# A change to a kernel

A Trainium2 kernel in raw Bass. Each change is traced through the code before it is run; then its result is given, and at the end why.

## The reference

~~~python
import numpy as np
import jax
import jax.numpy as jnp
def _softmax(x, axis=-1):
    return jax.nn.softmax(x, axis=axis)
def _gelu(x):
    return jax.nn.gelu(x, approximate=True)
def _silu(x):
    return jax.nn.silu(x)
def _sigmoid(x):
    return jax.nn.sigmoid(x)
def _layernorm(x, axis=-1, eps=1e-5):
    m = jnp.mean(x, axis=axis, keepdims=True)
    v = jnp.var(x, axis=axis, keepdims=True)
    return (x - m) / jnp.sqrt(v + eps)
def _scatter_add(tgt, idx, src, axis=0):
    return tgt.at[idx].add(src)
def _segment_sum(src, seg, n):
    return jax.ops.segment_sum(src, seg, n)
kernel_name = 'mk_conv_preact_d1_conv_nchw64_8447ec'
def setup_inputs(seed: int = 0):
    np.random.seed(seed)
    _w = jnp.asarray
    def _rec_inputs():
        import jax
        import jax.numpy as jnp
        _gk = jax.random.key(seed)
        x = -0.0009438 + 1 * jax.random.normal(jax.random.fold_in(_gk, 1), (2, 64, 96, 96), jnp.float32)
        return x
    x = _rec_inputs()
    def _L0_conv_setup():
        import jax, jax.numpy as jnp
        import numpy as np
        C = 64
        def conv1x1(x, w, b):
            return jnp.einsum('bchw,oc->bohw', x, w) + b[None, :, None, None]
        key = jax.random.key(seed)
        ks = jax.random.split(key, 7)
        B, H, W = (2, 96, 96)
        s = 1.0 / np.sqrt(C)
        return {'frame': jax.random.normal(ks[0], (B, C, H, W), dtype=jnp.float32), 'theta_w': jax.random.uniform(ks[1], (C, C), jnp.float32, -s, s), 'theta_b': jax.random.uniform(ks[2], (C,), jnp.float32, -s, s), 'phi_w': jax.random.uniform(ks[3], (C, C), jnp.float32, -s, s), 'phi_b': jax.random.uniform(ks[4], (C,), jnp.float32, -s, s), 'W_w': jax.random.uniform(ks[5], (C, C), jnp.float32, -s, s), 'W_b': jax.random.uniform(ks[6], (C,), jnp.float32, -s, s)}
    _L0_conv_all = _L0_conv_setup()
    _L0_conv_in = {k: v for k, v in _L0_conv_all.items() if k in ('theta_w', 'theta_b', 'phi_w', 'phi_b', 'W_w', 'W_b', )}
    del _L0_conv_all
    return {
        "x": x,
        "L0_conv_theta_w": _L0_conv_in["theta_w"],
        "L0_conv_theta_b": _L0_conv_in["theta_b"],
        "L0_conv_phi_w": _L0_conv_in["phi_w"],
        "L0_conv_phi_b": _L0_conv_in["phi_b"],
        "L0_conv_W_w": _L0_conv_in["W_w"],
        "L0_conv_W_b": _L0_conv_in["W_b"],
    }
def reference(x, L0_conv_theta_w, L0_conv_theta_b, L0_conv_phi_w, L0_conv_phi_b, L0_conv_W_w, L0_conv_W_b):
    import jax
    import jax.numpy as jnp
    def _L0_conv_ref(frame, theta_w, theta_b, phi_w, phi_b, W_w, W_b):
        import jax, jax.numpy as jnp
        import numpy as np
        C = 64
        def conv1x1(x, w, b):
            return jnp.einsum('bchw,oc->bohw', x, w) + b[None, :, None, None]
        B, Cc, H, Wd = frame.shape
        N = H * Wd
        x = conv1x1(frame, theta_w, theta_b).reshape(B, Cc, N).transpose(0, 2, 1)
        y = conv1x1(frame, phi_w, phi_b).reshape(B, Cc, N)
        scores = jnp.einsum('bnc,bcm->bnm', x, y)
        attn = jax.nn.softmax(scores, axis=1)
        z = jnp.einsum('bnm,bnc->bmc', attn.transpose(0, 2, 1).transpose(0, 2, 1), x)
        z = jnp.einsum('bnm,bmc->bnc', attn, x)
        z = z.transpose(0, 2, 1).reshape(B, Cc, H, Wd)
        return conv1x1(z, W_w, W_b)
    def _gn(v, G=32, eps=1e-5):
        B_, C_, H_, W_ = v.shape
        g = v.reshape(B_, G, C_ // G, H_, W_)
        m = jnp.mean(g, axis=(2, 3, 4), keepdims=True)
        s = jnp.var(g, axis=(2, 3, 4), keepdims=True)
        return ((g - m) / jnp.sqrt(s + eps)).reshape(v.shape)
    def _ln_c(v, eps=1e-6):
        m = jnp.mean(v, axis=1, keepdims=True)
        s = jnp.var(v, axis=1, keepdims=True)
        return (v - m) / jnp.sqrt(s + eps)
    def _ln_t(v, eps=1e-5):
        m = jnp.mean(v, axis=-1, keepdims=True)
        s = jnp.var(v, axis=-1, keepdims=True)
        return (v - m) / jnp.sqrt(s + eps)
    def _to_tokens(v):
        B_, C_, H_, W_ = v.shape
        return v.reshape(B_, C_, H_ * W_).transpose(0, 2, 1)
    def _from_tokens(t, like):
        B_, C_, H_, W_ = like.shape
        return t.transpose(0, 2, 1).reshape(B_, C_, H_, W_)
    x = x + _L0_conv_ref(_gn(x), L0_conv_theta_w, L0_conv_theta_b, L0_conv_phi_w, L0_conv_phi_b, L0_conv_W_w, L0_conv_W_b)
    return x
_drawn_inputs = setup_inputs
def setup_inputs(seed=0):
    import zlib
    import numpy as np
    out = dict(_drawn_inputs(seed))
    spreads = {}
    factors = {}
    for name, (base, spread) in spreads.items():
        noise = np.random.default_rng([zlib.crc32(name.encode()), seed]).standard_normal(out[name].shape)
        drawn = base * np.exp(spread * noise) if base else spread * noise
        out[name] = jnp.asarray(drawn.astype(out[name].dtype))
    for name, factor in factors.items():
        out[name] = (out[name] * factor).astype(out[name].dtype)
    return out
~~~

## The kernel

This version passes the check below. Lines that stand in the diff are not repeated here, as marked.

~~~python
from contextlib import ExitStack
# ... lines 2 to 8 stand in the diff
NORM_GROUPS = 32
NORM_EPS = 1e-5
P = 128
HALF = 512
CHUNK = 2 * HALF
# ... lines 14 to 28 stand in the diff
    UNITS = NCH * G
    GROUPS = N // (P * G)
    TG = B * GROUPS
    GM = G * P
    OWN = GM // 2
    SWAP = GROUPS - 1
    LAST = TG * NCH - 1
    TAIL = TG * NCH - LOW_LAG
    assert C * 2 == P and N % CHUNK == 0 and N % GM == 0 and B == 2
    assert UNITS % RING == 0
    with ExitStack() as ctx:
        def sb(name, shape, dt=F32):
            return ctx.enter_context(nc.sbuf_tensor(name, shape, dt))
        def sem(name):
            return ctx.enter_context(nc.semaphore(name))
        probs = sb("probs", [P, SLOTS, G, CHUNK])
        raw = sb("raw", [P, NCH, HALF])
        acc = sb("acc", [P, NCH, HALF])
        v_scaled = sb("v_scaled", [P, 2, NCH, G, C])
        y = sb("y", [P, 2, GM])
# ... lines 49 to 56 stand in the diff
        made_weights = sb("made_weights", [P, 3 * C + 1])
        A_T, WX_T, v_bias = (made_weights[:, i * C:(i + 1) * C] for i in range(3))
        y_b = made_weights[:, 3 * C:3 * C + 1]
        first_weights = sb("first_weights", [P, 2 * C])
        neg_max = sb("neg_max", [P, 2, UNITS])
        chunk_sum = sb("chunk_sum", [P, 2, UNITS])
        neg_max_all = sb("neg_max_all", [P, G])
        max_diff = sb("max_diff", [P, UNITS])
        correction = sb("correction", [P, UNITS])
        corrected_sum = sb("corrected_sum", [P, UNITS])
        total = sb("total", [P, G])
        inv_total = sb("inv_total", [P, G])
        factor = sb("factor", [P, NCH, G])
        bn = sb("bn", [P, NCH, 6])
        half_stat = sb("half_stat", [P, B, 2])
        mean = sb("mean", [P, B])
# ... lines 73 to 83 stand in the diff
        warm_ready = sem("warm_ready")
        wide_loaded = sem("wide_loaded")
        narrow_loaded = sem("narrow_loaded")
        x0_loaded = [sem(f"x0_loaded{k}") for k in range(len(LOADS))]
        x_group_loaded = [sem(f"x_group_loaded{k}") for k in range(2)]
        stage_loaded = sem("stage_loaded")
        raw_loaded = [sem(f"raw_loaded{j}") for j in range(NCH)]
        out_stored = [sem(f"out_stored{j}") for j in range(NCH)]
        table_ready = sem("table_ready")
# ... lines 93 to 98 stand in the diff
        second_made = sem("second_made")
        spread_full = sem("spread_full")
# ... lines 101 to 107 stand in the diff
        group_ready = sem("group_ready")
        row0_full = sem("row0_full")
        row1_full = sem("row1_full")
        yv_read = sem("yv_read")
        y_copied = [sem(f"y_copied{k}") for k in range(2)]
        scores_made = sem("scores_made")
        max_taken = sem("max_taken")
        probs_made = sem("probs_made")
        dve_step = sem("dve_step")
        diff_made = sem("diff_made")
        correction_made = sem("correction_made")
        factor_made = sem("factor_made")
        v_made = sem("v_made")
        z_done = sem("z_done")
        added = sem("added")
        low_added = sem("low_added")
        x_halves = x.rearrange("b c (h j n) -> b h c j n", h=2, n=HALF)
        out_halves = out.rearrange("b c (h j n) -> b h c j n", h=2, n=HALF)
        V_PIECES = ((0, 1), (1, 3), (3, NCH))
        v_piece_at = {j0: i for i, (j0, _) in enumerate(V_PIECES)}
        LINKS = 4
        filled = []
        filled.append(("first y",))
        filled.append(("yv", 0))
        for t in range(TG):
            for j in range(NCH):
                for b in range(G):
                    filled.append(("scores", t, G * j + b))
                if j == PREPARE and t < TG - 1:
                    filled.append(("yv", t + 1))
                if t == SWAP and j == 0:
                    filled.append(("mean", 1))
                if t == SWAP and j == 1:
                    filled.append(("variance", 1))
        position = {what: i for i, what in enumerate(filled)}
        def slot(*what):
            return position[what] % RING
        def place(c):
            return c // NCH, c % NCH
        def z_place(c, row):
            if c < TAIL:
                return zbank[:, c % 2, :]
            return ring[:, (len(filled) + c - TAIL) % RING, row * HALF:(row + 1) * HALF]
        def turns(turn):
            for t in range(TG + 1):
                turn(t)
        block = ctx.enter_context(nc.Block())
        @block.sync
        def _(sp):
            for k, (j0, j1) in enumerate(LOADS):
                sp.dma_start(raw[0:C, j0:j1, :], x_halves[0, 0, :, j0:j1, :]).then_inc(x0_loaded[k], 16)
            def load_group(batch, t, parity):
                m0 = (t - batch * GROUPS) * GM
# ... lines 161 to 172 stand in the diff
            def load_stage(n):
                for h in range(2):
                    sp.dma_start(stage[h * C:(h + 1) * C, :], x_halves[1, h, :, n % NCH, :]
                                 ).then_inc(stage_loaded, 16)
            def store(c):
                group, j = place(c)
                sp.wait_ge(added, c + 1)
                for h in range(2):
                    sp.dma_start(out_halves[group // GROUPS, h, :, j, :],
                                 acc[h * C:(h + 1) * C, j, :]).then_inc(out_stored[j], 16)
            def load_raw(j):
                sp.wait_ge(scores_made, UNITS * SWAP + G * j + G)
                for h in range(2):
# ... lines 186 to 194 stand in the diff
                        if n:
                            sp.wait_ge(bn_taken, NCH + n)
                        load_stage(n)
                        if n == PREPARE + 1:
                            copy_y(t + 1)
                for j in range(NCH):
                    if t == SWAP:
                        load_raw(j)
                    if j == PREPARE and t < TG - 1 and t != SWAP - 1:
                        copy_y(t + 1)
                    if GROUPS <= t < GROUPS + 2:
                        c = NCH * t + j - ADD_LAG
                        if c // NCH == SWAP:
                            store(c)
            turns(turn)
            for c in range(LAST - NCH + 1, LAST + 1):
                store(c)
            for j in range(NCH):
                sp.wait_ge(out_stored[j], 32 * B)
        @block.tensor
        def _(pe):
            def wait_slot(*what):
                if position[what] < RING:
                    return
# ... lines 219 to 230 stand in the diff
                place_in = slot("scores", t, k)
                if b == 0:
                    if t == GROUPS:
                        pe.wait_ge(raw_loaded[j], 32)
# ... lines 235 to 246 stand in the diff
                last.then_inc(scores_made, 1)
            def second_product(row, c, b, first, final):
                group, j = place(c)
                rows = slice(row * C, (row + 1) * C)
                for h in range(2):
                    last = nc.tensor.matmul(
                        z_place(c, row)[h * C:(h + 1) * C, :], v_scaled[rows, group % 2, j, b, :],
                        probs[rows, c % SLOTS, b, h * HALF:(h + 1) * HALF], start=first, stop=final)
                return last
            def second_products(t, j, between):
                low, up = NCH * t + j - LOW_LAG, NCH * t + j - UP_LAG
                has_low, has_up = 0 <= low <= LAST, up >= 0
                if has_low:
                    group, at = place(low)
                    if at in v_piece_at:
                        pe.wait_ge(v_made, len(V_PIECES) * group + v_piece_at[at] + 1)
                    if low >= 2 and t < TG:
                        pe.wait_ge(added, low - 1)
                    if t == TG:
                        n = low - TAIL
                        if n < RING:
                            held = filled[len(filled) - RING + n]
                            pe.wait_ge(probs_made, UNITS * held[1] + held[2] + 1)
                        else:
                            pe.wait_ge(added, low - RING + 1)
                for b in range(G):
                    if has_low:
                        last = second_product(0, low, b, b == 0, low >= TAIL and b == G - 1)
                    if has_up:
                        if b == 0 and up < TAIL:
                            pe.wait_ge(z_done, NCH * t + j - LOW_LAG)
                        last = second_product(1, up, b, up >= TAIL and b == 0, b == G - 1)
                    if b == G - 2:
                        between()
                last.then_inc(z_done, 1)
# ... lines 282 to 297 stand in the diff
                        last = nc.tensor.matmul(ring[half * C:(half + 1) * C, 1, b * C:(b + 1) * C],
                                                x_group[0:C, 0, m0:m0 + C], first_weights[0:C, C:2 * C],
                                                start=True, stop=True)
                last.then_inc(first_v_full, 1)
            def make_yv(t, place_in):
                parity = t % 2
                pe.wait_ge(group_ready, t)
                for b in (0, 2, 1):
                    r = b // 2
                    rows = slice(r * C, (r + 1) * C)
                    for half in range(2):
                        m0 = b * P + half * C
                        last = nc.tensor.matmul(
                            ring[half * C:(half + 1) * C, place_in, V_AT + b * V_STEP:V_AT + b * V_STEP + C],
                            x_group[rows, parity, m0:m0 + C], WX_T[rows, :], start=True, stop=True)
                last_of_row = [None, None]
                for half in range(2):
                    for third in range(3):
                        r = min(third, 1)
                        rows = slice(r * C, (r + 1) * C)
                        m0 = half * OWN + third * C
                        at = Y_AT + third * Y_STEP
                        last_of_row[r] = nc.tensor.matmul(
                            ring[half * C:(half + 1) * C, place_in, at:at + C],
                            A_T[rows, :], x_group[rows, parity, m0:m0 + C], start=True, stop=True)
                last_of_row[0].then_inc(row0_full, 1)
                last_of_row[1].then_inc(row1_full, 1)
            def make_means(batch, place_in):
                stat = half_stat[:, batch, 0:1]
                nc.tensor.matmul(ring[:, place_in, HALF:HALF + 1], norm_spread_sb, stat, start=True, stop=True
                                 ).then_inc(spread_full, 1)
                nc.tensor.matmul(ring[:, place_in, 0:1], norm_mean_sb, stat, start=True, stop=True
                                 ).then_inc(mean_full, 1)
# ... lines 331 to 344 stand in the diff
            nc.tensor.matmul(ring[:, 1, 0:C], phi2_sb, theta2_sb[:, 0:C], start=True, stop=True)
            nc.tensor.matmul(ring[:, 1, C:2 * C], theta2_sb, W_T_sb, start=True, stop=True)
# ... lines 347 to 352 stand in the diff
                    if t < TG:
                        for k in range(G * j, G * j + G):
                            scores(t, k)
                    def between():
                        if j == PREPARE and t < TG - 1:
                            wait_slot("yv", t + 1)
                            make_yv(t + 1, slot("yv", t + 1))
                        if t == SWAP and j == 0:
                            wait_slot("mean", 1)
                            pe.wait_ge(half_stat_made, 2)
                            make_means(1, slot("mean", 1))
                        if t == SWAP and j == 1:
                            wait_slot("variance", 1)
                            pe.wait_ge(second_made, 2)
                            make_variance(1, slot("variance", 1))
                    if NCH * t + j >= LOW_LAG:
                        second_products(t, j, between)
                    else:
                        between()
            turns(turn)
            for j in range(NCH, NCH + UP_LAG - NCH):
                second_products(TG, j, lambda: None)
        @block.scalar
        def _(act):
            for k, (j0, j1) in enumerate(LOADS):
# ... lines 378 to 384 stand in the diff
                if t == TG:
                    return
                for j in range(NCH):
                    if NCH * t + j >= SLOTS:
                        act.wait_ge(z_done, NCH * t + j - SLOTS + UP_LAG - LOW_LAG + 1)
                    for b in range(G):
                        k = G * j + b
                        act.wait_ge(max_taken, UNITS * t + k + 1)
                        nc.scalar.activation(probs[:, (NCH * t + j) % SLOTS, b, :],
# ... lines 394 to 399 stand in the diff
        @block.vector
        def _(dve):
            stat_steps = [0]
            def stat_link(ins):
                stat_steps[0] += 1
                ins.then_inc(stat_step, 1)
                dve.wait_ge(stat_step, stat_steps[0])
            def aggregate(batch):
                dve.wait_ge(bn_taken, NCH * (batch + 1))
                nc.vector.bn_aggr(half_stat[:, batch, :], bn[:, :, :].rearrange("p j s -> p (j s)")
                                  ).then_inc(half_stat_made, 1)
            def second_moment(batch, slot):
                spread = ring[:, slot, HALF:HALF + 1]
                dve.wait_ge(spread_full, batch + 1)
                nc.vector.scalar_tensor_tensor(second[:, batch:batch + 1], spread, spread,
                                               half_stat[:, batch, 1:2], ALU.mult, ALU.add).then_inc(second_made, 1)
                dve.wait_ge(mean_full, batch + 1)
# ... lines 417 to 451 stand in the diff
                    nc.vector.tensor_scalar(y[:, parity, 0:OWN].rearrange("p (i n) -> p i n", i=3), y_made,
                                            y_b, scale, ALU.add, ALU.mult).then_inc(yv_read, 1)
                if t > 0:
                    dve.wait_ge(v_made, len(V_PIECES) * t)
                nc.vector.tensor_tensor(v[:, parity, :, :], v_parts,
                                        v_bias.unsqueeze(1).to_broadcast([P, G, C]), ALU.add).then_inc(yv_read, 1)
            def add_low_z(c):
                dve.wait_ge(z_done, c + 1)
                at = place(c)[1]
                nc.vector.tensor_tensor(acc[:, at, :], z_place(c, 0), acc[:, at, :], ALU.add).then_inc(low_added, 1)
            def add_z(t, j):
                c = NCH * t + j - ADD_LAG
                group, at = place(c)
                if TAIL <= c + 1 <= LAST:
                    add_low_z(c + 1)
                if c >= TAIL:
                    dve.wait_ge(low_added, c - TAIL + 1)
                dve.wait_ge(z_done, NCH * t + j - ADD_LAG + 2)
                if group == GROUPS:
                    dve.wait_ge(out_stored[at], 32)
                if group % GROUPS == 0:
                    ins = nc.vector.tensor_tensor(acc[:, at, :], z_place(c, 1), raw[:, at, :], ALU.add)
                elif group % GROUPS == SWAP:
                    ins = nc.vector.scalar_tensor_tensor(acc[:, at, :], z_place(c, 1), W_b, acc[:, at, :],
                                                         ALU.add, ALU.add)
                else:
                    ins = nc.vector.tensor_tensor(acc[:, at, :], z_place(c, 1), acc[:, at, :], ALU.add)
                ins.then_inc(added, 1)
            def take_max(t, k):
                dve.wait_ge(scores_made, UNITS * t + k + 1)
                nc.vector.tensor_reduce(neg_max[:, t % 2, k:k + 1], ring[:, slot("scores", t, k), :],
                                        AX.X, ALU.max, negate=True).then_inc(max_taken, 1)
            def join_maxima(t):
                dve.wait_ge(max_taken, UNITS * t + UNITS)
                chunk_max = neg_max[:, t % 2, :].rearrange("p (j b) -> p j b", b=G)
                nc.vector.tensor_reduce(neg_max_all[:, :], chunk_max.rearrange("p j b -> p b j"), AX.X, ALU.min
                                        ).then_inc(dve_step, 1)
                dve.wait_ge(dve_step, LINKS * t + 1)
                nc.vector.tensor_tensor(max_diff[:, :].rearrange("p (j b) -> p j b", b=G),
                                        neg_max_all[:, :].unsqueeze(1).to_broadcast([P, NCH, G]),
                                        chunk_max, ALU.subtract).then_inc(diff_made, 1)
            def join_sums(t, parity):
                dve.wait_ge(correction_made, t + 1)
                dve.wait_ge(probs_made, UNITS * t + UNITS)
                nc.vector.tensor_tensor(corrected_sum[:, :], chunk_sum[:, parity, :], correction[:, :], ALU.mult
                                        ).then_inc(dve_step, 1)
                dve.wait_ge(dve_step, LINKS * t + 2)
                nc.vector.tensor_reduce(total[:, :], corrected_sum[:, :].rearrange("p (j b) -> p b j", b=G),
                                        AX.X, ALU.add).then_inc(dve_step, 1)
                dve.wait_ge(dve_step, LINKS * t + 3)
                nc.vector.reciprocal(inv_total[:, :], total[:, :]).then_inc(dve_step, 1)
                dve.wait_ge(dve_step, LINKS * t + 4)
                nc.vector.tensor_tensor(factor[:, :, :], correction[:, :].rearrange("p (j b) -> p j b", b=G),
                                        inv_total[:, :].unsqueeze(1).to_broadcast([P, NCH, G]),
                                        ALU.mult).then_inc(factor_made, 1)
            nc.vector.memset(table_load[:, :], 0.0).then_inc(table_ready, 1)
            for k, (j0, j1) in enumerate(LOADS):
                dve.wait_ge(x0_loaded[k], 32)
                for j in range(j0, j1):
# ... lines 511 to 524 stand in the diff
                    if NCH * t + j >= ADD_LAG:
                        add_z(t, j)
                    if t == TG:
                        if j == 0:
                            join_sums(TG - 1, (TG - 1) % 2)
                        continue
                    for k in range(G * j, G * j + G):
                        take_max(t, k)
                        if k == 0 and t:
                            join_sums(t - 1, (t - 1) % 2)
                    if j == NCH - 1:
                        join_maxima(t)
                    if j == PREPARE and t < TG - 1:
                        take_yv(t)
                    if t == SWAP - 1:
                        dve.wait_ge(stage_loaded, 32 * (j + 1))
                        nc.vector.bn_stats(bn[:, j, :], stage[:, :]).then_inc(bn_taken, 1)
                        if j == NCH - 1:
                            aggregate(1)
                    if t == SWAP and j == 0:
                        second_moment(1, slot("mean", 1))
                    if t == SWAP and j == 1:
                        inverse_root(1, slot("variance", 1))
            turns(turn)
            for j in range(NCH, NCH + ADD_LAG - NCH):
# ... lines 550 to 563 stand in the diff
                if t:
                    parity = (t - 1) % 2
                    pool.wait_ge(factor_made, t)
                    if t >= 2:
                        pool.wait_ge(z_done, NCH * t - 2 * NCH + 1)
                    for j0, j1 in V_PIECES:
                        nc.gpsimd.tensor_tensor(
                            v_scaled[:, parity, j0:j1, :, :],
                            v[:, parity, :, :].unsqueeze(1).to_broadcast([P, j1 - j0, G, C]),
                            factor[:, j0:j1, :].unsqueeze(3).to_broadcast([P, j1 - j0, G, C]),
                            ALU.mult).then_inc(v_made, 1)
                if t < TG - 1:
                    normalise_group(t)
            turns(turn)
def kernel(x, L0_conv_theta_w, L0_conv_theta_b, L0_conv_phi_w, L0_conv_phi_b, L0_conv_W_w, L0_conv_W_b):
    import numpy as np
    import concourse.bacc as bacc
    from concourse.bass_utils import run_bass_kernel_spmd as run
    x = np.asarray(x)
    B, C, H, W = x.shape
    channel = np.arange(2 * C) % C
    per_group = C // NORM_GROUPS
    same = channel[:, None] // per_group == channel[None, :] // per_group
    theta, phi, W_out, theta_b, phi_b, W_b = (np.asarray(a) for a in (
        L0_conv_theta_w, L0_conv_phi_w, L0_conv_W_w, L0_conv_theta_b, L0_conv_phi_b, L0_conv_W_b))
# ... lines 589 to 595 stand in the diff
    nc = bacc.Bacc("TRN2", target_bir_lowering=False, num_devices=1)
    args = [nc.dram_tensor(name, a.shape, mybir.dt.from_np(a.dtype), kind="ExternalInput").ap()
            for name, a in arrays.items()]
    out = nc.dram_tensor("out", (B, C, H * W), F32, kind="ExternalOutput").ap()
    attention_kernel(nc, *args, out)
    result = run(nc, [arrays], core_ids=[0])
    return result.results[0]["out"].reshape(B, C, H, W)
~~~

## The check

Each version is built for the chip and then run in the instruction-level simulator with its race detector on. The run must end, and the outputs must be finite and agree with the reference within bounds. A version can fail by a data race, a semaphore race, a deadlock, NaN or inf, wrong values, a read of memory that it has not written, or a refusal by the build. The simulator fills memory that was never written with NaN and refuses most reads of bytes that still belong to an earlier tile. The race detector takes semaphore waits and drains, with what follows from them, as order. Queue order serves between TensorE's matmuls and transposes, except in the row-tile case below; on another engine it does not order a compute instruction's write after an earlier compute instruction's read, whatever the distance. It also counts as data races, when nothing orders them, two engines on one PSUM bank and 32-partition quadrant, reads included; two matmuls from different row tiles of one tiling mode into one bank and quadrant; and two Pool instructions in which different Q7 cores both read or both write the same 16 partitions, the cores being counted from each operand's start partition. A wait on an engine's compute instruction covers its earlier compute instructions. Most reads of SBUF or PSUM bytes last written under another tensor's name are refused, padding included.

## Change 1, to the kernel above

~~~diff
--- before.py
+++ after.py
@@ -2,7 +2,6 @@
 import concourse.bass as bass
 from concourse import mybir
 F32 = mybir.dt.float32
-I32 = mybir.dt.int32
 ACT = mybir.ActivationFunctionType
 ALU = mybir.AluOpType
 AX = mybir.AxisListType
@@ -14,15 +13,13 @@
 G = 3
 RING = 3
 SLOTS = 12
-LOADS = ((0, 2), (2, 4), (4, 6), (6, 8), (8, 9))
+LOADS = ((0, 2), (2, 4), (4, 6), (6, 7), (7, 8), (8, 9))
 LOW_LAG = 10
 UP_LAG = LOW_LAG + 1
 V_AT, V_STEP, Y_AT, Y_STEP = 192, 192, 256, 256
 ADD_LAG = UP_LAG + 1
 PREPARE = 5
-WARM_UP = 5
-RSQRT_GUESS = 0x5F3759DF
-NEWTON_STEPS = 3
+WARM_UP = ((0, 3), (2, 1), (4, 1))
 def attention_kernel(nc, x, wide_weights, narrow_weights, out):
     B, C, N = x.shape
     NCH = N // CHUNK
@@ -49,8 +46,8 @@
         v = sb("v", [P, 2, G, C])
         x_group = sb("x_group", [P, 2, GM])
         stage = sb("stage", [P, HALF])
-        wide_sb = sb("wide_sb", [P, 2 * P + 1])
-        norm_mean_sb, norm_spread_sb, W_b = wide_sb[:, 0:P], wide_sb[:, P:2 * P], wide_sb[:, 2 * P:2 * P + 1]
+        wide_sb = sb("wide_sb", [P, 2 * P + 2])
+        norm_mean_sb, norm_spread_sb, W_b, eps = wide_sb[:, 0:P], wide_sb[:, P:2 * P], wide_sb[:, 2 * P:2 * P + 1], wide_sb[:, 2 * P + 1:]
         narrow_sb = v_scaled[0:C, 1, :, :, :].rearrange("p j b c -> p (j b c)")[:, 0:3 * P + C + 1]
         phi2_sb, theta2_sb, theta_b_wide = (narrow_sb[:, i * P:(i + 1) * P] for i in range(3))
         W_T_sb, phi_b = narrow_sb[:, 3 * P:3 * P + C], narrow_sb[:, 3 * P + C:3 * P + C + 1]
@@ -73,11 +70,10 @@
         rstd = sb("rstd", [P, B])
         second = sb("second", [P, B])
         variance = sb("variance", [P, 1])
-        shifted = sb("shifted", [P, 1], I32)
-        guess = sb("guess", [P, 1], I32)
+        log_variance = sb("log_variance", [P, 1])
+        root = sb("root", [P, 1])
         y0 = sb("y0", [P, 1])
         newton = sb("newton", [P, 1])
-        root_step = sb("root_step", [P, 1])
         table_load = sb("table_load", [P, 1])
         ring = ctx.enter_context(nc.psum_tensor("ring", [P, RING, CHUNK], F32))
         zbank = ctx.enter_context(nc.psum_tensor("zbank", [P, 2, HALF], F32))
@@ -93,6 +89,7 @@
         weights_full = sem("weights_full")
         weights_made = sem("weights_made")
         first_weights_made = sem("first_weights_made")
+        first_y_full = sem("first_y_full")
         first_v_full = sem("first_v_full")
         bn_taken = sem("bn_taken")
         half_stat_made = sem("half_stat_made")
@@ -101,7 +98,8 @@
         mean_full = sem("mean_full")
         mean_made = sem("mean_made")
         variance_full = sem("variance_full")
-        variance_read = sem("variance_read")
+        log_made = sem("log_made")
+        root_guessed = sem("root_guessed")
         rstd_made = sem("rstd_made")
         stat_step = sem("stat_step")
         group0_ready = sem("group0_ready")
@@ -161,12 +159,11 @@
                 for h in range(2):
                     sp.dma_start(x_group[h * C:(h + 1) * C, parity, :],
                                  x[batch, :, bass.ds(m0, GM)]).then_inc(x_group_loaded[parity], 16)
-            load_group(0, 0, 0)
             sp.dma_start(narrow_sb[:, :], narrow_weights).then_inc(narrow_loaded, 16)
             load_group(0, 1, 1)
             def copy_y(t):
                 parity = t % 2
-                sp.wait_ge(yv_read, 2 * t + 1)
+                sp.wait_ge(yv_read, 2 * t + 2)
                 for h in range(2):
                     own, other = slice(h * C, (h + 1) * C), slice((1 - h) * C, (2 - h) * C)
                     sp.dma_start(y[other, parity, OWN:GM], y[own, parity, 0:OWN]).then_inc(y_copied[parity], 16)
@@ -186,9 +183,12 @@
                     sp.dma_start(raw[h * C:(h + 1) * C, j, :], x_halves[1, h, :, j, :]).then_inc(raw_loaded[j], 16)
             def turn(t):
                 if t + 2 < TG:
-                    sp.wait_ge(row0_full, t + 1)
-                    sp.wait_ge(row1_full, t + 1)
-                    sp.wait_ge(first_v_full, 1)
+                    if t:
+                        sp.wait_ge(row0_full, t)
+                        sp.wait_ge(row1_full, t)
+                    else:
+                        sp.wait_ge(first_y_full, 2)
+                        sp.wait_ge(first_v_full, 1)
                     load_group((t + 2) // GROUPS, t + 2, t % 2)
                 if t == SWAP - 1:
                     for n in range(NCH):
@@ -219,12 +219,14 @@
                 held = filled[position[what] - RING]
                 if held[0] == "scores":
                     pe.wait_ge(probs_made, UNITS * held[1] + held[2] + 1)
+                elif held[0] == "first y":
+                    pe.wait_ge(yv_read, 2)
                 elif held[0] == "yv":
-                    pe.wait_ge(yv_read, 2 * held[1] + 2)
+                    pe.wait_ge(yv_read, 2 * held[1] + 3)
                 elif held[0] == "mean":
                     pe.wait_ge(mean_made, 2)
                 elif held[0] == "variance":
-                    pe.wait_ge(variance_read, 2)
+                    pe.wait_ge(rstd_made, 2)
             def scores(t, k):
                 j, b = k // G, k % G
                 wait_slot("scores", t, k)
@@ -235,12 +237,12 @@
                     if t == 0 and j == 0:
                         pe.wait_ge(yv_read, 1)
                     if t and j == 0:
-                        pe.wait_ge(yv_read, 2 * t + 1)
+                        pe.wait_ge(yv_read, 2 * t + 2)
                         pe.wait_ge(y_copied[t % 2], 32 * ((t + 1) // 2))
                 for r in range(2):
                     rows = slice(r * C, (r + 1) * C)
                     for half in range(2):
-                        m0 = (b * P + half * C + r * OWN) % GM
+                        m0 = (b * P + half * C + (r * OWN if t else 0)) % GM
                         last = nc.tensor.matmul(
                             ring[half * C:(half + 1) * C, place_in, r * HALF:(r + 1) * HALF],
                             y[rows, t % 2, m0:m0 + C], raw[rows, j, :], start=True, stop=True)
@@ -282,16 +284,13 @@
             def make_first_yv():
                 pe.wait_ge(group0_ready, 1)
                 pe.wait_ge(first_weights_made, 1)
-                last_of_row = [None, None]
-                for half in range(2):
-                    for r in range(2):
-                        rows = slice(r * C, (r + 1) * C)
-                        m0 = (half + r) % 2 * OWN
-                        last_of_row[r] = nc.tensor.matmul(
-                            ring[half * C:(half + 1) * C, 0, r * HALF:r * HALF + OWN],
-                            first_weights[rows, 0:C], x_group[rows, 0, m0:m0 + OWN], start=True, stop=True)
-                last_of_row[0].then_inc(row0_full, 1)
-                last_of_row[1].then_inc(row1_full, 1)
+                for bank, m0, m1 in ((0, 0, P), (1, P, GM)):
+                    for half in range(2):
+                        last = nc.tensor.matmul(
+                            ring[half * C:(half + 1) * C, 0, bank * HALF:bank * HALF + m1 - m0],
+                            first_weights[0:C, 0:C], x_group[0:C, 0, m0:m1], start=True, stop=True)
+                    last.then_inc(first_y_full, 1)
+                pe.wait_ge(first_weights_made, 2)
                 for b in range(G):
                     for half in range(2):
                         m0 = b * P + half * C
@@ -331,14 +330,21 @@
             def make_variance(batch, place_in):
                 nc.tensor.matmul(ring[:, place_in, HALF:HALF + 1], norm_mean_sb, second[:, batch:batch + 1],
                                  start=True, stop=True).then_inc(variance_full, 1)
+            def warm_up(columns):
+                for r in range(2):
+                    ones = probs[r * C:(r + 1) * C, SLOTS - 1, 0, :]
+                    for half in range(2):
+                        nc.tensor.matmul(zbank[half * C:(half + 1) * C, r, 0:columns], ones[:, 0:C],
+                                         ones[:, 0:columns], start=True, stop=True)
             pe.wait_ge(warm_ready, 1)
-            pe.wait_ge(x0_loaded[0], 32)
-            zeros = probs[0:C, SLOTS - 1, 0, :]
-            for n in range(WARM_UP):
-                nc.tensor.matmul(zbank[0:C, 0, :], zeros[:, 0:C], zeros[:, 0:HALF], start=True, stop=True)
+            for k, times in WARM_UP:
+                pe.wait_ge(x0_loaded[k], 32)
+                for n in range(times):
+                    warm_up(HALF)
             pe.wait_ge(wide_loaded, 16)
             pe.wait_ge(half_stat_made, 1)
             make_means(0, 2)
+            warm_up(HALF // 2)
             pe.wait_ge(second_made, 1)
             make_variance(0, 2)
             pe.wait_ge(narrow_loaded, 16)
@@ -347,6 +353,7 @@
             nc.tensor.matmul(ring[:, 1, 2 * C:3 * C], theta_b_wide, W_T_sb, start=True, stop=True)
             nc.tensor.matmul(ring[:, 1, 3 * C:3 * C + 1], theta2_sb, phi_b, start=True, stop=True
                              ).then_inc(weights_full, 1)
+            warm_up(HALF // 2)
             make_first_yv()
             def turn(t):
                 for j in range(NCH):
@@ -378,7 +385,14 @@
                 act.dma_start(raw[C:P, j0:j1, :], x_halves[0, 1, :, j0:j1, :]).then_inc(x0_loaded[k], 16)
             act.dma_start(wide_sb[:, :], wide_weights).then_inc(wide_loaded, 16)
             act.wait_ge(table_ready, 1)
-            nc.scalar.activation(table_load[:, :], table_load[:, :], ACT.Exp)
+            nc.scalar.activation(table_load[:, :], table_load[:, :], ACT.Ln)
+            def guess_root(batch, slot):
+                act.wait_ge(variance_full, batch + 1)
+                nc.scalar.activation(log_variance[:, :], ring[:, slot, HALF:HALF + 1], ACT.Ln, bias=eps
+                                     ).then_inc(log_made, 1)
+                act.wait_ge(log_made, batch + 1)
+                nc.scalar.activation(root[:, :], log_variance[:, :], ACT.Exp, scale=-0.5).then_inc(root_guessed, 1)
+            guess_root(0, 2)
             act.wait_ge(weights_full, 1)
             nc.scalar.activation(made_weights[:, :], ring[:, 1, 0:3 * C + 1], ACT.Copy).then_inc(weights_made, 1)
             def turn(t):
@@ -394,6 +408,8 @@
                                              ring[:, slot("scores", t, k), :], ACT.Exp,
                                              bias=neg_max[:, t % 2, k:k + 1],
                                              accum_out=chunk_sum[:, t % 2, k:k + 1]).then_inc(probs_made, 1)
+                    if t == SWAP and j == 1:
+                        guess_root(1, slot("variance", 1))
                 act.wait_ge(diff_made, t + 1)
                 nc.scalar.activation(correction[:, :], max_diff[:, :], ACT.Exp).then_inc(correction_made, 1)
             turns(turn)
@@ -417,35 +433,28 @@
                 nc.vector.tensor_copy(mean[:, batch:batch + 1], ring[:, slot, 0:1]).then_inc(mean_made, 1)
                 dve.wait_ge(mean_made, batch + 1)
             def inverse_root(batch, slot):
-                dve.wait_ge(variance_full, batch + 1)
-                nc.vector.tensor_scalar(variance[:, :], ring[:, slot, HALF:HALF + 1], NORM_EPS, None,
-                                        ALU.add).then_inc(variance_read, 1)
-                dve.wait_ge(variance_read, batch + 1)
-                stat_link(nc.vector.tensor_scalar(shifted[:, :], variance[:, :].bitcast(I32), 1, None,
-                                                  ALU.logical_shift_right))
-                stat_link(nc.vector.tensor_scalar(guess[:, :], shifted[:, :], -1.0, float(RSQRT_GUESS),
-                                                  ALU.mult, ALU.add))
-                root = guess[:, :].bitcast(F32)
-                for s in range(NEWTON_STEPS):
-                    stat_link(nc.vector.scalar_tensor_tensor(y0[:, :], root, variance[:, :], root, ALU.mult, ALU.mult))
-                    stat_link(nc.vector.tensor_scalar(newton[:, :], y0[:, :], -0.5, 1.5, ALU.mult, ALU.add))
-                    if s < NEWTON_STEPS - 1:
-                        stat_link(nc.vector.tensor_tensor(root_step[:, :], root, newton[:, :], ALU.mult))
-                        root = root_step[:, :]
-                nc.vector.tensor_tensor(rstd[:, batch:batch + 1], root, newton[:, :], ALU.mult).then_inc(rstd_made, 1)
+                dve.wait_ge(root_guessed, batch + 1)
+                spread = ring[:, slot, HALF:HALF + 1]
+                stat_link(nc.vector.tensor_scalar(variance[:, :], spread, NORM_EPS, None, ALU.add))
+                stat_link(nc.vector.scalar_tensor_tensor(y0[:, :], root[:, :], variance[:, :], root[:, :],
+                                                         ALU.mult, ALU.mult))
+                stat_link(nc.vector.tensor_scalar(newton[:, :], y0[:, :], -0.5, 1.5, ALU.mult, ALU.add))
+                nc.vector.tensor_tensor(rstd[:, batch:batch + 1], root[:, :], newton[:, :], ALU.mult
+                                        ).then_inc(rstd_made, 1)
             def take_yv(t):
                 parity, batch = (t + 1) % 2, (t + 1) // GROUPS
                 scale = rstd[:, batch:batch + 1]
                 dve.wait_ge(rstd_made, batch + 1)
-                dve.wait_ge(row0_full, t + 2)
-                dve.wait_ge(row1_full, t + 2)
                 if t < 0:
-                    y_made = ring[:, 0, :].rearrange("p (r n) -> p r n", r=2)[:, :, 0:OWN]
                     v_parts = ring[:, 1, 0:G * C].rearrange("p (b c) -> p b c", b=G)
-                    nc.vector.tensor_scalar(y[:, 0, :].rearrange("p (r n) -> p r n", r=2), y_made, y_b, scale,
-                                            ALU.add, ALU.mult).then_inc(yv_read, 1)
+                    for bank, m0, m1 in ((0, 0, P), (1, P, GM)):
+                        dve.wait_ge(first_y_full, bank + 1)
+                        nc.vector.tensor_scalar(y[:, 0, m0:m1], ring[:, 0, bank * HALF:bank * HALF + m1 - m0],
+                                                y_b, scale, ALU.add, ALU.mult).then_inc(yv_read, 1)
                     dve.wait_ge(first_v_full, 1)
                 else:
+                    dve.wait_ge(row0_full, t + 1)
+                    dve.wait_ge(row1_full, t + 1)
                     made = ring[:, slot("yv", t + 1), :]
                     y_made = made[:, Y_AT:Y_AT + 3 * Y_STEP].rearrange("p (i n) -> p i n", i=3)[:, :, 0:C]
                     v_parts = made[:, V_AT:V_AT + G * V_STEP].rearrange("p (b c) -> p b c", b=G)[:, :, 0:C]
@@ -511,14 +520,14 @@
                     nc.vector.bn_stats(bn[:, j, :], raw[:, j, :]).then_inc(bn_taken, 1)
             aggregate(0)
             second_moment(0, 2)
-            dve.wait_ge(x_group_loaded[0], 32)
-            nc.vector.tensor_scalar(x_group[:, 0, :], x_group[:, 0, :], mean[:, 0:1], None,
+            nc.vector.tensor_scalar(x_group[0:C, 0, :], raw[0:C, 0, 0:GM], mean[0:C, 0:1], None,
                                     ALU.subtract).then_inc(group0_ready, 1)
             inverse_root(0, 2)
             dve.wait_ge(rstd_made, 1)
             dve.wait_ge(weights_made, 1)
-            nc.vector.tensor_scalar(first_weights[:, :], made_weights[:, 0:2 * C], rstd[:, 0:1], None,
-                                    ALU.mult).then_inc(first_weights_made, 1)
+            for i in range(2):
+                nc.vector.tensor_scalar(first_weights[:, i * C:(i + 1) * C], made_weights[:, i * C:(i + 1) * C],
+                                        rstd[:, 0:1], None, ALU.mult).then_inc(first_weights_made, 1)
             take_yv(-1)
             def turn(t):
                 for j in range(NCH):
@@ -550,14 +559,14 @@
                 add_z(TG, j)
         @block.gpsimd
         def _(pool):
-            nc.gpsimd.memset(probs[0:C, SLOTS - 1, 0, 0:HALF], 0.0).then_inc(warm_ready, 1)
+            nc.gpsimd.memset(probs[:, SLOTS - 1, 0, 0:HALF], 1.0).then_inc(warm_ready, 1)
             def normalise(dst, src, batch):
                 return nc.gpsimd.tensor_scalar(dst, src, mean[:, batch:batch + 1], rstd[:, batch:batch + 1],
                                                ALU.subtract, ALU.mult)
             def normalise_group(t):
                 parity = (t + 1) % 2
                 pool.wait_ge(rstd_made, (t + 1) // GROUPS + 1)
-                pool.wait_ge(x_group_loaded[parity], 32 * ((t + 1) // 2 + 1))
+                pool.wait_ge(x_group_loaded[parity], 32 * ((t + 1) // 2 + parity))
                 group = x_group[:, parity, :]
                 normalise(group, group, (t + 1) // GROUPS).then_inc(group_ready, 1)
             def turn(t):
@@ -589,7 +598,8 @@
     norm_mean = np.where(same, np.float32(1 / (2 * per_group)), np.float32(0))
     arrays = {
         "x": np.ascontiguousarray(x.reshape(B, C, H * W)),
-        "wide_weights": np.concatenate([norm_mean, np.eye(2 * C, dtype=np.float32) - norm_mean, np.tile(W_b, 2)[:, None]], axis=1),
+        "wide_weights": np.concatenate([norm_mean, np.eye(2 * C, dtype=np.float32) - norm_mean, np.tile(W_b, 2)[:, None],
+                                        np.full((2 * C, 1), NORM_EPS, np.float32)], axis=1),
         "narrow_weights": np.concatenate([np.tile(phi, (1, 2)), np.tile(theta, (1, 2)),
                                           np.tile(theta_b[:, None], (1, 2 * C)), W_out.T, phi_b[:, None]], axis=1),
     }
~~~

### Trace

1. The diff, hunk by hunk.
- `I32` goes. `LOADS` gets six entries. `WARM_UP` becomes pairs. `RSQRT_GUESS` and `NEWTON_STEPS` go.
- `wide_sb` gains the column `eps`. `shifted`, `guess` and `root_step` go; `log_variance` and `root` come.
- Semaphores `first_y_full`, `log_made` and `root_guessed` come; `variance_read` goes.
- SP no longer loads group 0. `copy_y` waits for one more `yv_read`. The waits of `load_group` are recounted.
- PE: the slot waits, the y offsets of turn 0, `make_first_yv` and `warm_up` change.
- ACT: a first Ln, and `guess_root` twice.
- DVE: `inverse_root`, `take_yv`, group 0's source, and `first_weights` in two pieces.
- Pool: a wider memset of ones, and a new count for `x_group_loaded`. Host: an eps column.

2. Sizes. N = 9216, so NCH = 9, G = 3, GM = 384, OWN = 192, UNITS = 27, GROUPS = 24 and SWAP = 23. Ring slot s holds PSUM banks 2s and 2s+1 of `ring`; `zbank` holds two more.

3. `LOADS` covers 0..9 without a gap. SP and ACT each add 16 to every `x0_loaded[k]`, and the waits are for 32. `WARM_UP` uses k = 0, 2, 4, all existing. DVE still waits for all six before it aggregates its statistics, so `raw` is ordered for the later scores through `yv_read`.

4. Warm-up operands. `ones` is `probs[r*C:(r+1)*C, 11, 0, :]` and at most columns 0:512 are read. The memset now writes all 128 partitions of those columns, and `pe.wait_ge(warm_ready, 1)` precedes. Do two row tiles meet in one bank? The output is `zbank[..., r, 0:columns]`, so row tile 0 has zbank 0 and row tile 1 has zbank 1; the halves are different quadrants. The real c = 1 low product (row tile 0) later uses zbank 1, but PE has by then waited on `v_made`, which follows DVE work fed by later PE instructions. ACT first writes probs slot 11 at chunk 11, after `max_taken`, which follows later PE work. The value 64 left in `zbank` is overwritten, because `first` is true for low b = 0.

5. Start-up chain. PE makes means in slot 2 (banks 4, 5), then waits `second_made` and writes the variance in bank 5. ACT's `guess_root(0, 2)` waits `variance_full` 1. `eps` lies in `wide_sb`, which ACT does not itself wait for; PE waited `wide_loaded` 16 before that matmul, so the order follows. ACT then waits `log_made` before Exp. DVE waits `root_guessed` before reading the same bank, so ACT and DVE do not meet there. The weights copy on ACT now stands after `guess_root`, and PE makes the variance before the weights: no cycle.

6. `inverse_root`: variance+eps, then root²·variance, then 1.5−0.5·that, each closed by `stat_link`; finally `root*newton`. One Newton step on exp(−0.5·ln(var+eps)) squares an already small error. Batch 1 rewrites `newton` after `rstd_made` 1 has been waited for. ACT rewrites `root` and `log_variance` for batch 1 only after `variance_full` 2, which depends on `second_made` 2, a later DVE instruction than batch 0's readers.

7. Group 0. `x_group[0:C, 0, :]` is written from `raw[0:C, 0, 0:GM]`; 384 < 512, so this is batch 0, positions 0..383, with the mean waited for. Does anything read rows C:P of that slot? `make_first_yv` reads `x_group[0:C, 0, ...]` only, y and v alike. Both halves write the same y to both partition halves in natural order, which fits `r * OWN if t else 0`.

8. First y and v. Bank 0 gets y 0:128, bank 1 gets 128:384, each with its `first_y_full`. DVE reads bank 0 after count 1, while PE writes bank 1. V in bank 2 needs `first_weights_made` 2, which follows `weights_made`, hence ACT's read of that bank. The first y needs only count 1, the slice 0:C.

9. `yv_read` counts: first y 1 and 2, first v 3; group g ≥ 1 has y at 2g+2 and v at 2g+3. `copy_y(t)` and scores wait 2t+2; the held yv waits 2·held+3. Scores (0,0) sits in slot 2, waits count 1 and reads y 0:128 only; that wait also covers the variance readers in bank 5. Scores (0,1) in slot 0 displaces "first y" and waits 2; scores (0,2) in slot 1 waits 3. All match.

10. `x_group` counts. Parity 0 loads are groups 2, 4, ...; group 2 waits 32·(1+0), one load. Group 1 waits 32, group 3 waits 64. At turn 0 SP waits `first_y_full` 2 and `first_v_full` before reloading slot 0. At turn t ≥ 1 it waits row counts t; `make_yv(t)` is the t-th increment. `take_yv(t)` waits t+1, group t+1. The removed waits are replaced, except DVE's on `x_group_loaded[0]`, which goes with the load of group 0.

11. Batch 1 at t = 23. Order: scores 0–2, mean, 3–5, variance, 6, 7, 8. Scores 5 waits `mean_made` 2, given after DVE's j = 0. PE makes the variance at j = 1 after probs of scores 3 and `second_made` 2. ACT finishes k = 5, then waits `variance_full` 2; DVE finishes `take_max` of 5, then waits `root_guessed` 2. Scores 8 waits `rstd_made` 2, which covers both readers of the bank. ACT needs z_done 9t−9 at j = 1, given by PE's j = 0. No cycle.

12. The first ACT instruction: `table_load` is set to 0.0, and the new line is `ACT.Ln` of it in place. Ln(0) is −inf, where Exp gave 1. Does it travel? No printed line reads `table_load` afterwards, so it reaches no output. The stated requirement binds the outputs; whether an intermediate inf alone stops the run is not shown. This stays the one open hazard. In `guess_root`, Ln takes variance plus eps, positive.

13. Operands: `eps` and `root` are [P,1] fp32 in SBUF; `spread` is the single PSUM input of its DVE instruction. The host array has 2P+2 columns, as the tile does.

14. Weighing: counts, banks and values close. The riskiest new access is ACT's read of the variance bank beside DVE's, closed by `dve.wait_ge(root_guessed, batch + 1)`. The remaining risk is the −inf in the dead `table_load`, which would be an E if the simulator judges every intermediate. The forecast is a pass.

Verdict before the run: it passes the check (chance of passing: 73 in 100).

### Result

The version produced NaN or inf.

~~~text
NonfiniteError: dt.float32@table_load_set:[[1, 128], [1, 1]]_acted has 128 nonfinite elements, 100%
~~~

## Trying a fix

Step 12 found this fault. The message names `table_load` and 128 nonfinite elements, 100% of its [P, 1] shape: `nc.vector.memset(table_load[:, :], 0.0)` feeds the new `ACT.Ln`, whose result is −inf. The input must be positive; the memset supplies it while keeping the Ln.

~~~diff
--- before.py
+++ after.py
@@ -514,5 +514,5 @@
                                         inv_total[:, :].unsqueeze(1).to_broadcast([P, NCH, G]),
                                         ALU.mult).then_inc(factor_made, 1)
-            nc.vector.memset(table_load[:, :], 0.0).then_inc(table_ready, 1)
+            nc.vector.memset(table_load[:, :], 1.0).then_inc(table_ready, 1)
             for k, (j0, j1) in enumerate(LOADS):
                 dve.wait_ge(x0_loaded[k], 32)
~~~

With 1.0 in all 128 partitions the first Ln gives 0, which is finite, and no printed line reads `table_load` afterwards. No count, size or wait changes, so the patch itself brings no new order to check. The other Ln takes a variance plus `eps`, which is positive. What remains is a second fault that the early stop hid, such as a race around the variance bank or a miscounted wait. The printed counts close, so a pass is likely. Chance of passing: 85 in 100.

The patched version passed the check.

The run confirms that 1.0 in `table_load` clears the message and that no second fault stood behind it under the check; the patched version was not run on a chip. The nonfinite value is no longer made. No printed line reads `table_load` after the activation, so by the printed code the patch changes no output, and what it satisfies is the check. It adds no wait and gives up no part of the change. The memset is the one place that needs mending, as the other `ACT.Ln` has `bias=eps`.

## Why change 1 failed

The deciding rule comes from the check and the message: the check lists NaN or inf as a failure, and the message raises it for the result of an activation, although no printed line reads that tile afterwards. Before the change, `ACT.Exp` of the same zero gave 1, which is what protected the memset.

On a chip the dummy result would do no visible harm: the printed code has no reader of `table_load` after the activation, and the Trainium skill's ScalarE page says ±0 short-circuits to a per-function constant. So only the checker objects, by the code; not run on a chip.

The trace in hindsight. Step 12 found the exact instruction and value, "Ln(0) is −inf", and then leaned on "The stated requirement binds the outputs". Step 14 kept it as the remaining risk and forecast a pass. The assumption was that a dead tile may go unjudged. The check asks for finite outputs, but it also lists NaN or inf among the ways a version fails, without limiting it to outputs, so this write was not excluded. The memset of 0.0 and the new Ln are both printed, and the argument is 0 on every schedule, so the hazard should have decided the verdict.

Step 1 lists the first Ln but does not note that the memset feeding it is absent from the diff.

Step 11's "z_done 9t−9 at j = 1" holds: the printed wait gives 9t + 1 − 12 + 1 + 1 = 9t − 9. Step 10's "`make_yv(t)` is the t-th increment" also holds once the first y no longer counts. The counts and waits of steps 8 to 11 agree with the pass of the patched version, which leaves them as they were.

To carry over. When an activation changes its function, evaluate the new function at the values that its unchanged input supplies, here the constant of a memset. Treat a non-finite result of an activation as a failure under a check that lists NaN or inf without limiting it to outputs, even if nothing reads the tile.
